# A change to a kernel

A Trainium2 kernel in raw Bass. Each change is traced through the code before it is run; then its result is given, and at the end why.

## The inputs

From the reference program:

~~~python
kernel_name = 'mk_lm_tower_d1_tok_ids1024_r4_b682ab'
~~~

The reference program's inputs, by name, type and shape:

~~~text
x: int32 [4, 1024]
L0_tok_projection: float32 [50257, 256]
L0_attn_W_qkv: float32 [256, 768]
L0_attn_b_qkv: float32 [768]
L0_attn_W_proj: float32 [256, 256]
L0_attn_b_proj: float32 [256]
L0_ffn_W1: float32 [1024, 256]
L0_ffn_b1: float32 [1024]
L0_ffn_W2: float32 [256, 1024]
L0_ffn_b2: float32 [256]
~~~

## The kernel

This version passes the check below. Parts that the changes do not touch are left out, as marked.

~~~python
import concourse.bass as bass
from concourse import mybir
from contextlib import ExitStack
F32 = mybir.dt.float32
BF16 = mybir.dt.bfloat16
I32 = mybir.dt.int32
ALU = mybir.AluOpType
ACT = mybir.ActivationFunctionType
AX = mybir.AxisListType
B, N, D = 4, 1024, 256
H, HD = 16, 16
HID = 4 * D
P = 128
NT = N // P
DT = D // P
HT = HID // P
HPT = P // HD
GH = 4
NG = H // GH
SLOTS = NG * NT
HALF = 512
TERMS = 6
GUARD = TERMS * HD
EPS = 1e-5
LIMIT = 20.0
QB = 127.0
MAGIC = 1.5 * 2.0 ** 23
K_RUNS = [(0, 3), (3, 2), (5, 1)]
Q_PART = [0, 0, 0, 1, 1, 2]
CONSTANTS = 18
FRO2, FRO, K_SUM, K_MAX, X_SUM, Q_SUM, DENOM, TWICE, CONST, SHIFT = range(10)
def table(*rows):
    items = {s: [] for s in range(SLOTS)}
    for name, arg, s in rows:
        items[s].append((name, arg))
    return items
def preparation(stats, norm, xT, q, k, v, xsum, sq, sk, diag, qrow, stat, fold, split):
    return table(("gather", 0, 0), ("stats", 0, stats), ("norm", 0, norm),
                 *[("xT", u, xT[u]) for u in range(4)],
                 *[("q", u, q[u]) for u in range(4)],
                 *[("k", u, k[u]) for u in range(4)],
                 ("xsum", 0, xsum), *[("sq", i, sq[i]) for i in range(DT)],
                 *[("sk", i, sk[i]) for i in range(DT)], ("diag", 0, diag),
                 ("qrow", 0, qrow), ("qrow", 1, qrow), ("stat", 0, stat[0]), ("stat", 1, stat[1]),
                 ("fold", 0, fold),
                 *[("split", which, split[n]) for n, which in enumerate(SPLITS)],
                 *[("v", u, v[u]) for u in range(4)])
def feed_forwards(proj, rstd, xq, xqT, up, gelu, gq, gT, down, store):
    rows = [("load", 0, 0), ("rstd", 0, rstd)]
    for t in range(NT):
        rows += [("down", t, down[t]), ("gT", t, gT[t]), ("gq", t, gq[t]), ("up", t, up[t]),
                 ("xqT", t, xqT[t]), ("xq", t, xq[t]), ("proj", t, proj[t])]
    rows.sort(key=lambda row: row[2])
    for tiles, s in gelu:
        rows.append(("gelu", tiles, s))
    return table(*rows, ("store", 0, store))
SPLITS = [("k", 0), ("q", 0), ("k", 1), ("q", 1)]
W_ITEMS = table(("wabs", 0, 21), ("wsum", 0, 22), ("wsum", 1, 22), ("tern", 0, 23), ("tern", 1, 25),
                ("wT", 0, 25), ("wT", 1, 25), ("wT", 2, 28), ("wT", 3, 28))
W_NAMES = ("wabs", "wsum", "tern", "wT")
R_ITEMS = preparation(stats=3, norm=4, xT=(5, 6, 7, 8), q=(9, 10, 11, 12), k=(16, 16, 16, 16),
                      v=(22, 22, 22, 22), xsum=9, sq=(13, 14), sk=(17, 18), diag=18, qrow=19,
                      stat=(19, 20), fold=21, split=(22, 24, 26, 28))
F_ITEMS = feed_forwards(proj=(5, 5, 6, 6, 7, 7, 8, 8), rstd=9, xq=(10, 11, 12, 13, 16, 17, 18, 19),
                        xqT=(11, 12, 13, 14, 17, 18, 19, 20), up=(12, 13, 14, 15, 18, 19, 20, 21),
                        gelu=((range(0, 4), 16), (range(4, 8), 22)),
                        gq=(17, 18, 19, 20, 23, 24, 25, 26), gT=(18, 19, 20, 21, 24, 25, 26, 27),
                        down=(19, 20, 21, 22, 25, 26, 27, 28), store=29)
PRE_ITEMS = table(("gather", 0, 0), ("stats", 0, 0), ("norm", 0, 0), *[("xT", u, 0) for u in range(4)],
                  ("q", 0, 1), ("k", 0, 1), ("xsum", 0, 1), ("q", 1, 1), ("k", 1, 1), ("q", 2, 1), ("sq", 0, 1),
                  ("k", 2, 1), ("sk", 0, 1), ("q", 3, 1), ("k", 3, 1), ("sq", 1, 1), ("sk", 1, 1),
                  ("diag", 0, 1), ("qrow", 0, 2), ("qrow", 1, 2), ("stat", 0, 2), ("stat", 1, 2),
                  ("fold", 0, 2), *[("split", which, 3) for which in SPLITS],
                  *[("v", u, 4) for u in range(4)])
TAIL_ITEMS = table(*[("proj", t, 0) for t in range(NT)], ("rstd", 0, 0),
                   *[(name, range(t, t + 1) if name == "gelu" else t, n + 2)
                     for n in range(-1, NT + 2)
                     for name, t in (("xq", n + 1), ("gT", n - 2), ("up", n), ("gelu", n),
                                     ("xqT", n + 1), ("gq", n - 1), ("down", n - 2)) if 0 <= t < NT],
                   ("store", 0, SLOTS - 1))
UNITS_OF = {"proj": 1, "xqT": 1, "up": 2, "gT": 1, "down": 1,
            "wsum": 1, "wT": 1, "xT": 1, "q": 1, "k": 1, "v": 1, "qrow": 1, "stat": 1}
def plan(*tables):
    items, first, n = [], {}, 0
    for s in range(SLOTS):
        here = [it for table in tables for it in table[s]]
        for it in here:
            if it[0] in UNITS_OF:
                first[it] = n
                n += UNITS_OF[it[0]]
        items.append(here)
    return items, first, n
ALONE, FIRST = plan(PRE_ITEMS), plan(R_ITEMS, W_ITEMS)
BOTH, LAST, TAIL = plan(R_ITEMS, F_ITEMS), plan(F_ITEMS), plan(TAIL_ITEMS)
# ... lines 95 to 97 left out
def rounds(b):
    return b * BOTH[2] + (BASE_1 - BOTH[2])
def units_before(kind, slot):
    return sum(UNITS_OF.get(it[0], 0) for s in range(slot) for it in kind[0][s])
def starts(b, n):
    return isinstance(b, int) and b == n
def pass_wait(eng, sem):
    eng.sem_inc(sem, 1)
class Chain:
    def __init__(self, eng, sem, base):
        self.eng, self.sem, self.base, self.n = eng, sem, base, 0
    def inc(self, ins):
        ins.then_inc(self.sem, 1)
        self.n += 1
    def wait(self):
        self.eng.wait_ge(self.sem, self.base + self.n)
F_STEPS = 2 * NT - 1 + 1 + 6 * NT + 5 * NT
R_STEPS = 51
def block_kernel(nc, x, table, w_qkv, b_qkv, w_proj, b_proj, w1, b1, w2, b2, out):
# ... lines 117 to 119 left out
    with ctx:
        def sb(name, shape, dt=F32):
            return ctx.enter_context(nc.sbuf_tensor(name, shape, dt))
        def sem(name):
            return ctx.enter_context(nc.semaphore(name))
        parts_dram = nc.dram_tensor("parts_dram", (2, H, 3, HD, N), BF16, kind="Internal").ap()
        sums_dram = nc.dram_tensor("sums_dram", (GH, N), F32, kind="Internal").ap()
        inv_dram = nc.dram_tensor("inv_dram", (GH, N), F32, kind="Internal").ap()
# ... lines 128 to 150 left out
        xT = sb("xT", [P, DT, N])
# ... lines 152 to 154 left out
        diag = work[:, 0:N].rearrange("p (c n) -> p c n", c=8)
        absq = work[:, N:3 * N].rearrange("p (i n) -> p i n", i=DT)
        part = work[:, N:4 * N].bitcast(BF16).rearrange("p (r c n) -> p r c n", r=2, c=3)
        stat = sb("stat", [P, 8])
# ... lines 159 to 169 left out
        top_parts = sb("top_parts", [P, P], BF16)
        vn = sb("vn", [P, NT, D])
        qh = [sb(f"qh{i}", [P, GH, N], BF16) for i in range(2)]
        kh = [sb(f"kh{i}", [P, GH, N], BF16) for i in range(2)]
        vs = [sb(f"vs{i}", [P, NT, GH, 32]) for i in range(2)]
        probs = sb("probs", [P, 2, GH, N])
        o_sb = sb("o_sb", [P, N])
        o_div = sb("o_div", [P, N])
# ... lines 178 to 187 left out
        xq = sb("xq", [P, 2, D], BF16)
        xqT = sb("xqT", [P, 2, DT, P], BF16)
        hid = sb("hid", [P, 4, HID])
        gq = sb("gq", [P, 2, HID], BF16)
# ... lines 192 to 196 left out
        s_ps = ctx.enter_context(nc.psum_tensor("s_ps", [P, 2, 2, HALF], F32))
        o_ps = ctx.enter_context(nc.psum_tensor("o_ps", [P, 2, HALF], F32))
        m_ps = ctx.enter_context(nc.psum_tensor("m_ps", [P, 2, HALF], F32))
# ... lines 200 to 203 left out
        setup_step = sem("setup_step")
# ... lines 205 to 221 left out
        part_out = [sem(f"part_out{i}") for i in range(2)]
# ... lines 223 to 255 left out
            def one_round(b, kind, base, attention=True):
                items, first, _ = kind
                for s in range(SLOTS):
                    if attention:
                        slot(b, s, kind)
                    for it in items[s]:
                        items_of(it, b, base, first)
# ... lines 263 to 271 left out
        def _(pe):
            def setup():
                pe.wait_ge(w_in, 16 * 4)
                pe.wait_ge(const_step, CONSTANTS)
            def items_of(it, b, base, first):
                name, arg = it
# ... lines 278 to 281 left out
                bank = m_ps[:, local % 2, :]
                beta = b + 1 if name in ("xT", "q", "k", "v", "qrow", "stat") else b - 1
                needs = {"q": ("xT", 3), "k": ("xT", 3), "v": ("xT", 3), "up": ("xqT", arg),
                         "down": ("gT", arg)}.get(name)
                pe.wait_ge(unit_free, base + max(local - 1, first[needs] + 1 if needs else 0))
                if name == "wsum":
                    pe.wait_ge(setup_step, arg + 1)
                    nc.tensor.matmul(bank[:, 0:1], ones[:], w_abs[:, arg:arg + 1],
                                     start=True, stop=True).then_inc(unit_full, 1)
                elif name == "wT":
                    w, c = arg // 2, arg % 2
                    pe.wait_ge(setup_step, 6 if w == 0 else 8)
                    tiles = bank.bitcast(BF16).rearrange("p (j n) -> p j n", n=P)
                    for j in range(8):
                        if w == 0:
                            src = w1_bf[:, j * D + c * P:j * D + (c + 1) * P]
                        else:
                            src = w2_bf[:, c * HID + j * P:c * HID + (j + 1) * P]
# ... lines 300 to 372 left out
            def pv_half(b, s, half):
                g, j = s // NT, s % NT
                for hh in range(GH):
                    last = nc.tensor.matmul(o_ps[32 * hh:32 * hh + 32, half, :],
                                            vs[g % 2][:, j, hh, :],
                                            probs[:, s % 2, hh, half * HALF:(half + 1) * HALF],
                                            start=(j == 0), stop=(j == NT - 1))
                if half == 1:
                    last.then_inc(pv_done, 1)
            def pv_waits(b, s):
                g, j = s // NT, s % NT
                pe.wait_ge(exp_done, (b * SLOTS + s + 1) * GH)
                if j == 0:
                    pe.wait_ge(v_staged, b * NG + g + 1)
                    if g > 0 or not (starts(b, 0)):
                        pe.wait_ge(o_read, b * NG + g)
# ... lines 389 to 410 left out
            def slot(b, s, kind):
                g, j = s // NT, s % NT
                before_b = b * BOTH[2] + (BASE_1 - BOTH[2]) if not starts(b, 0) else BASE_0
                if s == 0:
                    pe.wait_ge(fold_ready, b + 1)
                    pass_wait(pe, passed_pe)
                    pe_wide["now"] = pe.value_load(wide[0:1, 0:1], min_val=0, max_val=1)
                    row_maxima(b, 0, before_b)
                if j == 0:
                    pe.wait_ge(staged[g % 2], (b * 2 + g // 2 + 1) * 16 * 9)
                    pe.wait_ge(guard_set, b * NG + g + 1)
                for hh in range(GH):
                    n = GH * s + hh
                    if n >= 2 or not (starts(b, 0)):
                        pe.wait_ge(exp_done, b * SLOTS * GH + n - 1)
                    for half in range(2):
                        last = nc.tensor.matmul(s_ps[:, n % 2, half, :],
                                                kh[g % 2][:, hh, j * P:(j + 1) * P],
                                                qh[g % 2][:, hh, half * HALF:(half + 1) * HALF],
                                                start=True, stop=True)
                    last.then_inc(s_full, 1)
                    if hh in (1, 2) and (s > 0 or not starts(b, 0)):
                        before = (b, s - 1) if s > 0 else (b - 1, SLOTS - 1)
                        if hh == 1:
                            pv_waits(*before)
                        pv_half(*before, hh - 1)
                if j == 0 and g + 1 < NG:
                    row_maxima(b, g + 1, before_b + units_before(kind, s))
            def close():
                pv_waits(B - 1, SLOTS - 1)
                pv_half(B - 1, SLOTS - 1, 0)
                pv_half(B - 1, SLOTS - 1, 1)
            run(setup, items_of, slot, close, pe)
        @block.scalar
        def _(act):
            def setup():
                act.dma_start(wqkv[:], w_qkv.rearrange("(k p) n -> p k n", p=P)).then_inc(w_in, 16)
                act.dma_start(wp[:], w_proj.rearrange("(k p) n -> p k n", p=P)).then_inc(w_in, 16)
                act.dma_start(bqk[:, 0:2], b_qkv[0:D].rearrange("(i p) -> p i", p=P),
                              allow_slow_non_contiguous=True).then_inc(w_in, 16)
                act.dma_start(bqk[:, 2:4], b_qkv[D:2 * D].rearrange("(i p) -> p i", p=P),
                              allow_slow_non_contiguous=True).then_inc(w_in, 16)
            def items_of(it, b, base, first):
                name, arg = it
                if name == "diag":
                    beta = b + 1
                    act.wait_ge(unit_free, base + first[("k", 3)] + 1)
                    if not starts(beta, 0):
                        for ring in range(2):
                            act.wait_ge(part_out[ring], beta * 2 * 3 * 16)
                    nc.scalar.activation(absq[:].rearrange("p i n -> p (i n)"),
                                         qk[:, 0, :, :].rearrange("p i n -> p (i n)"), ACT.Abs)\
                        .then_inc(absq_ready, 1)
                elif name == "gelu":
                    for t in arg:
                        act.wait_ge(unit_free, base + first[("up", t)] + 2)
                        nc.scalar.activation(hid[:, t % 4, :], hid[:, t % 4, :], ACT.Gelu).then_inc(gelu_done, 1)
            def slot(b, s, kind):
                for hh in range(GH):
                    n = GH * s + hh
                    act.wait_ge(s_full, b * SLOTS * GH + n + 1)
                    if hh == 0 and (s >= 2 or not (starts(b, 0))):
                        act.wait_ge(pv_done, b * SLOTS + s - 1)
                    nc.scalar.activation(probs[:, s % 2, hh, :],
                                         s_ps[:, n % 2, :, :].rearrange("p a n -> p (a n)"),
                                         ACT.Exp).then_inc(exp_done, 1)
            run(setup, items_of, slot, lambda: None, act)
        @block.sync
        def _(sp):
            def setup():
                sp.dma_start(idx_n[:], x_v[0]).then_inc(idx_n_in, 16)
                sp.dma_start(w1_raw.rearrange("p (j d) -> p j d", d=D),
                             w1.rearrange("(j p) d -> p j d", p=P)).then_inc(ffw_in, 16)
                sp.dma_start(w2_raw.rearrange("p (c n) -> p c n", n=HID),
                             w2.rearrange("(c p) n -> p c n", p=P)).then_inc(ffw_in, 16)
                for r in range(2):
                    sp.dma_start(bv[:, r, :], b_qkv[2 * D:3 * D].partition_broadcast(P)).then_inc(rows_in, 16)
                sp.dma_start(bp[:], b_proj.partition_broadcast(P)).then_inc(rows_in, 16)
                sp.dma_start(b1_row[:], b1.partition_broadcast(P)).then_inc(rows_in, 16)
                sp.dma_start(b2_row[:], b2.partition_broadcast(P)).then_inc(rows_in, 16)
            def stage(b, g):
                later = g >= 2 or not (starts(b, 0))
                if later:
                    sp.wait_ge(s_full, (b * NG + g - 1) * NT * GH)
                if g == 0:
                    for ring in range(2):
                        sp.wait_ge(part_out[ring], (b + 1) * 2 * 3 * 16)
                hs = slice(g * GH, (g + 1) * GH)
                for t0, n in K_RUNS:
                    sp.dma_start(kh[g % 2][t0 * HD:(t0 + n) * HD, :, :],
                                 parts_dram[1, hs, 0:n, :, :].rearrange("h c d n -> (c d) h n"))\
                      .then_inc(staged[g % 2], 16)
                for t, c in enumerate(Q_PART):
                    sp.dma_start(qh[g % 2][t * HD:(t + 1) * HD, :, :],
                                 parts_dram[0, hs, c, :, :].rearrange("h d n -> d h n"))\
                      .then_inc(staged[g % 2], 16)
            def invert(b, g):
                n = b * NG + g + 1
                sp.wait_ge(o_read, n)
                sp.dma_start(sums_dram, o_sb[HD:P:32, :]).then_inc(sums_out, 16)
                sp.wait_ge(sums_out, n * 16)
                sp.dma_start(sums[:], sums_dram.rearrange("h (a c) -> (h a) c", c=GH * N // P))\
# ... lines 513 to 520 left out
            def attn_rows(b, g):
                sp.wait_ge(o_norm, b * NG + g + 1)
                if g == 0 and not starts(b, 0):
                    sp.wait_ge(unit_full, last_proj(b))
                for hh in range(GH):
                    r = (g % 2) * GH * HD + hh * HD
                    sp.dma_start(attn[r:r + HD, g // 2, :], o_sb[32 * hh:32 * hh + HD, :])\
                      .then_inc(attn_in, 16)
            def last_proj(b):
                kind = LAST if isinstance(b, int) else BOTH
                return rounds(b) + kind[1][("proj", NT - 1)] + 1
            def items_of(it, b, base, first):
# ... lines 533 to 540 left out
                elif name == "split":
# ... lines 542 to 546 left out
                    if n == 0 and not (starts(b, -1)):
                        for ring in range(2):
                            sp.wait_ge(staged[ring], beta * 2 * 16 * 9)
                    for c in range(3):
                        sp.dma_start(parts_dram[w, i * HPT:(i + 1) * HPT, c, :, :], part[:, n % 2, c, :])\
                          .then_inc(part_out[n % 2], 16)
                    if n == 3:
                        stage(beta, 0)
                elif name == "store":
                    beta = b - 1
                    sp.wait_ge(unit_free, base + first[("down", NT - 1)] + 1)
                    sp.dma_start(out_v[beta], h2[:]).then_inc(out_done, 16)
            def slot(b, s, kind):
                g = s // NT
                if s % NT == 0:
                    if g + 1 < NG:
                        stage(b, g + 1)
                elif s % NT == 1:
                    if s > 1:
                        before = b, g - 1
                    elif not starts(b, 0):
                        before = b - 1, NG - 1
                    else:
                        return
                    invert(*before)
                    attn_rows(*before)
            def close():
                invert(B - 1, NG - 1)
                attn_rows(B - 1, NG - 1)
# ... lines 576 to 578 left out
        def _(pool):
            def setup():
                pool.wait_ge(idx_n_in, 16)
                gather(xn, idx_n, xn_in)
                step = Chain(pool, const_step, 0)
                step.inc(nc.gpsimd.memset(ones[:], 1.0))
                step.inc(nc.gpsimd.memset(ident[:], 0.0))
                step.inc(nc.gpsimd.memset(head_mask[:], 0.0))
                step.inc(nc.gpsimd.memset(guard_mask[:], 0.0))
                step.inc(nc.gpsimd.memset(half_c[:], 0.5))
                step.wait()
                step.inc(nc.gpsimd.affine_select(out=ident[:], in_=ident[:], compare_op=ALU.not_equal,
                                                 fill=1.0, base=0, pattern=[[-1, P]],
                                                 channel_multiplier=1))
                step.inc(nc.gpsimd.affine_select(out=guard_mask[:], in_=guard_mask[:],
                                                 compare_op=ALU.not_equal, fill=1.0, base=-GUARD,
                                                 pattern=[[-1, 3]], channel_multiplier=1))
                step.inc(nc.gpsimd.affine_select(out=head_mask[:, 0:HPT], in_=ones[:, 0:HPT],
                                                 compare_op=ALU.is_ge, fill=0.0, base=0,
                                                 pattern=[[-HD, HPT]], channel_multiplier=1))
                step.wait()
                step.inc(nc.gpsimd.affine_select(out=head_mask[:, 0:HPT], in_=head_mask[:, 0:HPT],
                                                 compare_op=ALU.is_ge, fill=0.0, base=HD - 1,
                                                 pattern=[[HD, HPT]], channel_multiplier=-1))
                step.inc(nc.gpsimd.tensor_copy(ident_bf[:], ident[:]))
                step.wait()
                step.inc(nc.gpsimd.memset(kh[0][GUARD:P, :, :], 1.0))
                step.inc(nc.gpsimd.memset(kh[1][GUARD:P, :, :], 1.0))
                step.wait()
                for i in range(2):
                    step.inc(nc.gpsimd.memset(vs[i][:], 0.0))
                step.inc(nc.gpsimd.memset(o_div[:], 1.0))
                step.inc(nc.gpsimd.memset(top_parts[:], 0.0))
                step.wait()
                for i in range(2):
                    step.inc(nc.gpsimd.memset(vs[i][:, :, :, HD:HD + 1], 1.0))
                step.wait()
            def gather(dst, idx, sem_in):
                pass_wait(pool, passed_pool)
                for t in range(NT):
                    nc.gpsimd.indirect_dma_start(
                        out=dst[:, t, :], out_offset=None, in_=table,
                        in_offset=bass.IndirectOffsetOnAxis(ap=idx[:, t:t + 1], axis=0)).then_inc(sem_in, 16)
            def root(var, root_out, sem_var, sem_root, beta):
                pool.wait_ge(sem_var, beta + 1)
                pass_wait(pool, passed_pool)
                nc.gpsimd.tensor_scalar(root_out[:], var, EPS, None, ALU.add).then_inc(sem_root, 1)
                pool.wait_ge(sem_root, 2 * beta + 1)
                nc.gpsimd.tensor_tensor(root_out[:], root_out[:], half_c[:, 0:NT], ALU.pow).then_inc(sem_root, 1)
            def items_of(it, b, base, first):
                name, arg = it
                if name == "gather" and not starts(b, -1):
                    beta = b + 1
                    pool.wait_ge(idx_n_in, (beta + 1) * 16)
                    pool.wait_ge(absq_ready, beta)
                    gather(xn, idx_n, xn_in)
                elif name == "stats":
                    beta = b + 1
                    root(mv[:, :, 1], sd, r_var, r_sd, beta)
                elif it == ("stat", 0):
                    beta = b + 1
                    pool.wait_ge(fro_sq, beta + 1)
                    nc.gpsimd.tensor_tensor(st[:, FRO, :], st[:, FRO2, :], half_c[:, 0:H], ALU.pow)\
                        .then_inc(fro_ready, 1)
                elif name == "split":
                    n, beta = SPLITS.index(arg), b + 1
                    pool.wait_ge(two_parts, beta * 4 + n + 1)
                    nc.gpsimd.tensor_tensor(part[:, n % 2, 2, :], rest, part[:, n % 2, 1, :],
                                            ALU.subtract).then_inc(part_ready, 1)
                elif name == "v" and arg == 3:
                    pool.wait_ge(unit_free, base + first[it] + 1)
                    stage(b + 1, 0)
                elif name == "load":
                    beta = b - 1
                    pool.wait_ge(idx_f_in, (beta + 1) * 16)
                    if not (starts(b, 1)):
                        pool.wait_ge(out_done, beta * 16)
                    gather(h2, idx_f, h2_in)
                    pool.wait_ge(h2_in, (beta + 1) * 16 * NT)
                    if starts(b, 1):
                        pool.wait_ge(rows_in, 16 * 5)
                    nc.gpsimd.tensor_tensor(h2[:], h2[:], bp[:].unsqueeze(1).to_broadcast([P, NT, D]),
                                            ALU.add).then_inc(h2_base, 1)
                elif name == "rstd":
                    root(mv2[:, :, 1], sd2, f_var, f_sd, b - 1)
                elif name == "xq":
                    pool.wait_ge(xq_ready, (b - 1) * NT + arg + 1)
                    nc.gpsimd.tensor_tensor(h2[:, arg, :], h2[:, arg, :], b2_row[:], ALU.add).then_inc(h2_b2, 1)
            def stage(b, g):
                if g >= 2 or not starts(b, 0):
                    pool.wait_ge(pv_done, (b * NG + g - 1) * NT)
                pass_wait(pool, passed_pool)
                nc.gpsimd.tensor_copy(vs[g % 2][:, :, :, 0:HD],
                                      vn[:, :, g * GH * HD:(g + 1) * GH * HD]
                                      .rearrange("p t (h d) -> p t h d", d=HD)).then_inc(v_staged, 1)
            def normalise(b, g):
                pool.wait_ge(inv_in, (b * NG + g + 1) * 16 * GH)
                nc.gpsimd.tensor_tensor(o_sb[:], o_sb[:], o_div[:], ALU.mult).then_inc(o_norm, 1)
            def slot(b, s, kind):
                g = s // NT
                if s % NT == (1 if s < NT else 0) and g + 1 < NG:
                    stage(b, g + 1)
                elif s % NT == 2:
                    if s > 2:
                        normalise(b, g - 1)
                    elif not starts(b, 0):
                        normalise(b - 1, NG - 1)
            def close():
                normalise(B - 1, NG - 1)
            run(setup, items_of, slot, close, pool)
        @block.vector
        def _(dve):
            V = nc.vector
            def setup():
                dve.wait_ge(w_in, 64)
                dve.wait_ge(rows_in, 16 * 5)
                dve.wait_ge(const_step, CONSTANTS)
            chains = {}
            def items_of(it, b, base, first):
                name, arg = it
                bank = None
# ... lines 700 to 712 left out
            def weights(it, base, first, bank):
                name, arg = it
                raws, terns = (w1_raw, w2_raw), (w1_bf, w2_bf)
                if name == "wabs":
                    dve.wait_ge(ffw_in, 32)
                    for w in range(2):
                        V.tensor_reduce(w_abs[:, w:w + 1], raws[w], AX.X, ALU.add,
                                        apply_absolute_value=True).then_inc(setup_step, 1)
                elif name == "wsum":
                    V.tensor_scalar(w_scale[:, arg:arg + 1], bank[:, 0:1], 1.0 / (HID * D), EPS,
                                    ALU.mult, ALU.max).then_inc(unit_free, 1)
                    if arg == 1:
                        dve.wait_ge(unit_free, base + first[it] + 1)
                        for c, half in enumerate((0.5, -0.5)):
                            V.tensor_scalar(w_half[:, 2 * c:2 * c + 2], w_scale[:], half, None, ALU.mult)\
                             .then_inc(setup_step, 1)
                elif name == "tern":
                    dve.wait_ge(setup_step, 4 + 2 * arg)
                    V.tensor_scalar(terns[arg], raws[arg], w_half[:, 2 + arg:3 + arg], None, ALU.is_lt)\
                     .then_inc(setup_step, 1)
                    dve.wait_ge(setup_step, 5 + 2 * arg)
                    V.scalar_tensor_tensor(out=terns[arg], in0=raws[arg], scalar=w_half[:, arg:arg + 1],
                                           in1=terns[arg], op0=ALU.is_gt, op1=ALU.subtract)\
                     .then_inc(setup_step, 1)
                elif arg < 2:
                    V.tensor_copy(w1T[:, arg, :], bank.bitcast(BF16)).then_inc(unit_free, 1)
                else:
# ... lines 740 to 743 left out
            def prepare(it, beta, base, first, bank, step):
                name, arg = it
                if name == "stats":
                    dve.wait_ge(xn_in, (beta + 1) * 16 * NT)
                    for t in range(NT):
                        step.inc(V.bn_stats(bst[:, t, :], xn[:, t, :]))
                    step.wait()
                    pass_wait(dve, passed_dve)
                    for t in range(NT):
                        last = V.bn_aggr(mv[:, t, :], bst[:, t, :])
                    last.then_inc(r_var, 1)
                elif name == "norm":
                    dve.wait_ge(r_sd, 2 * (beta + 1))
                    step.inc(V.reciprocal(sd[:], sd[:]))
                    step.wait()
                    for t in range(NT):
                        last = V.tensor_scalar(xn[:, t, :], xn[:, t, :], mv[:, t, 0:1], sd[:, t:t + 1],
                                               ALU.subtract, ALU.mult)
                    last.then_inc(xn_ready, 1)
                elif name == "xT":
                    dh, tg = arg // 2, arg % 2
                    V.tensor_copy(xT[:, dh, tg * HALF:(tg + 1) * HALF], bank).then_inc(unit_free, 1)
                elif name == "xsum":
                    dve.wait_ge(unit_free, base + first[("xT", 3)] + 1)
                    for dh in range(DT):
                        step.inc(V.tensor_reduce(pair[:, dh:dh + 1], xT[:, dh, :], AX.X, ALU.add,
                                                 apply_absolute_value=True))
                    step.wait()
                    step.inc(V.tensor_tensor(stat[:, 6:7], pair[:, 0:1], pair[:, 1:2], ALU.max))
                elif name in ("q", "k"):
# ... lines 774 to 783 left out
                elif name == "sq":
                    dve.wait_ge(unit_free, base + first[("q", 2 * arg + 1)] + 1)
                    step.wait()
                    step.inc(V.tensor_tensor_reduce(out=rest, in0=qk[:, 0, arg, :], in1=qk[:, 0, arg, :],
                                                    scale=1.0, scalar=0.0, op0=ALU.mult, op1=ALU.add,
# ... lines 789 to 795 left out
                elif name == "diag":
                    step.wait()
                    for c in range(4):
                        last = V.tensor_scalar(diag[:, c, :], ident[:], stat[:, c:c + 1], None, ALU.mult)
                    last.then_inc(diag_ready, 1)
                elif name == "qrow":
# ... lines 802 to 804 left out
                    if arg == 1:
                        dve.wait_ge(unit_free, base + first[it] + 1)
                        step.wait()
                        for c in range(4, 8):
                            last = V.tensor_scalar(diag[:, c, :], ident[:], stat[:, c:c + 1], None, ALU.mult)
                        last.then_inc(diag_ready, 1)
                elif name == "stat":
# ... lines 812 to 815 left out
                    else:
# ... lines 817 to 819 left out
                        V.tensor_reduce(st[:, Q_SUM, :].rearrange("p (i r) -> p i r", i=DT),
                                        rows[:, :, 0:HPT, :], AX.X, ALU.max).then_inc(unit_free, 1)
                elif name == "fold":
                    fold(beta, base, first, step)
                elif name == "split":
# ... lines 825 to 827 left out
                    if n >= 2:
                        dve.wait_ge(part_out[n % 2], (beta * 2 + 1) * 3 * 16)
                    if which == "q":
                        step.inc(V.tensor_scalar(src, src, scol[:, i:i + 1], None, ALU.mult))
                        step.wait()
                    step.inc(V.tensor_copy(part[:, n % 2, 0, :], src))
                    step.wait()
                    if n:
                        dve.wait_ge(part_ready, beta * 4 + n)
                    step.inc(V.tensor_tensor(rest, src, part[:, n % 2, 0, :], ALU.subtract))
                    step.wait()
                    V.tensor_copy(part[:, n % 2, 1, :], rest).then_inc(two_parts, 1)
                    if n == 3:
                        assert step.n == R_STEPS, step.n
                        set_guard(beta, 0)
            def fold(beta, base, first, step):
                def op(ins):
                    step.inc(ins)
                    step.wait()
                dve.wait_ge(unit_free, base + first[("stat", 1)] + 1)
                dve.wait_ge(fro_ready, beta + 1)
                op(V.tensor_scalar(st[:, DENOM, :], st[:, FRO, :], st[:, X_SUM, 0:1], None, ALU.mult))
                op(V.reciprocal(st[:, DENOM, :], st[:, DENOM, :]))
                step.inc(V.tensor_scalar(st[:, TWICE, :], st[:, DENOM, :], 2.0, None, ALU.mult))
                step.inc(V.tensor_tensor(st[:, SHIFT, :], st[:, Q_SUM, :], st[:, K_MAX, :], ALU.mult))
                step.inc(V.tensor_tensor(st[:, K_SUM, :], st[:, K_SUM, :], st[:, K_SUM, :], ALU.mult))
                op(V.tensor_tensor(st[:, Q_SUM, :], st[:, Q_SUM, :], st[:, Q_SUM, :], ALU.mult))
                step.inc(V.tensor_tensor(st[:, SHIFT, :], st[:, SHIFT, :], st[:, TWICE, :], ALU.mult))
                op(V.tensor_tensor(st[:, CONST, :], st[:, Q_SUM, :], st[:, K_SUM, :], ALU.add))
                op(V.tensor_reduce(bound[:], st[:, SHIFT, :], AX.X, ALU.max))
                step.inc(V.tensor_scalar(wide[:], bound[:], LIMIT, None, ALU.is_gt))
                op(V.scalar_tensor_tensor(out=st[:, CONST, :], in0=st[:, CONST, :], scalar=-1.0,
                                          in1=st[:, DENOM, :], op0=ALU.mult, op1=ALU.mult))
                op(V.tensor_tensor(st[:, SHIFT, :], st[:, SHIFT, :], st[:, CONST, :], ALU.add))
                op(V.tensor_tensor(gtmp[:], st[:, CONST, :], st[:, SHIFT, :], ALU.subtract))
                op(V.tensor_copy(gpart[:, 0, :], gtmp[:]))
                op(V.tensor_tensor(gtmp[:], gtmp[:], gpart[:, 0, :], ALU.subtract))
                op(V.tensor_copy(gpart[:, 1, :], gtmp[:]))
                op(V.tensor_tensor(gpart[:, 2, :], gtmp[:], gpart[:, 1, :], ALU.subtract))
                op(V.tensor_scalar(gsel[:], gpart[:, 0, :], guard_mask[:, 0:1], None, ALU.mult))
                op(V.scalar_tensor_tensor(out=gsel[:], in0=gpart[:, 1, :], scalar=guard_mask[:, 1:2],
                                          in1=gsel[:], op0=ALU.mult, op1=ALU.add))
                op(V.tensor_tensor(smul[:], head_mask[:, 0:HPT].unsqueeze(1).to_broadcast([P, DT, HPT]),
                                   st[:, TWICE, :].rearrange("p (i h) -> p i h", i=DT), ALU.mult))
                op(V.tensor_reduce(scol[:], smul[:], AX.X, ALU.add))
                if not starts(beta, 0):
                    dve.wait_ge(guard_set, beta * NG)
                V.scalar_tensor_tensor(out=gw[:], in0=gpart[:, 2, :], scalar=guard_mask[:, 2:3],
                                       in1=gsel[:], op0=ALU.mult, op1=ALU.add).then_inc(fold_ready, 1)
            def quantise(step, src, scales, w, dst, ready):
                def op(ins):
                    step.inc(ins)
                    step.wait()
                op(V.tensor_reduce(scales[:, 0:1], src, AX.X, ALU.max, apply_absolute_value=True))
                op(V.tensor_scalar(scales[:, 1:2], scales[:, 0:1], EPS, 1.0 / QB, ALU.max, ALU.mult))
                op(V.reciprocal(scales[:, 2:3], scales[:, 1:2]))
                step.inc(V.tensor_scalar(scales[:, 3:4], scales[:, 1:2], w_scale[:, w:w + 1], None, ALU.mult))
                op(V.tensor_scalar(src, src, scales[:, 2:3], MAGIC, ALU.mult, ALU.add))
                V.tensor_scalar(dst, src, -MAGIC, QB, ALU.add, ALU.min).then_inc(ready, 1)
            def feed_forward(it, beta, base, first, bank, step):
                name, t = it
                if name == "proj":
# ... lines 890 to 893 left out
                    step.inc(V.bn_stats(bst2[:, t, :], h2[:, t, :]))
                    step.wait()
                    pass_wait(dve, passed_dve)
                    aggr = V.bn_aggr(mv2[:, t, :], bst2[:, t, :])
# ... lines 898 to 904 left out
                elif name == "xq":
                    step.wait()
                    step.inc(V.tensor_scalar(xf[:], h2[:, t, :], mv2[:, t, 0:1], sd2[:, t:t + 1],
                                             ALU.subtract, ALU.mult))
                    step.wait()
                    quantise(step, xf[:], sx[:, t, :], 0, xq[:, t % 2, :], xq_ready)
                elif name == "xqT":
                    V.tensor_copy(xqT[:, t % 2, :, :].rearrange("p k n -> p (k n)"),
                                  bank.bitcast(BF16)[:, 0:D]).then_inc(unit_free, 1)
                elif name == "up":
                    step.wait()
                    for c in range(2):
                        u = base + first[it] + c
# ... lines 918 to 928 left out
                elif name == "down":
                    step.wait()
                    dve.wait_ge(h2_b2, beta * NT + t + 1)
                    V.scalar_tensor_tensor(out=h2[:, t, :], in0=bank[:, 0:D], scalar=sg[:, t, 3:4],
# ... lines 933 to 936 left out
            def take_o(b, g):
                dve.wait_ge(pv_done, b * SLOTS + (g + 1) * NT)
                if g > 0 or not starts(b, 0):
                    dve.wait_ge(attn_in, (b * NG + g) * 16 * GH)
                V.tensor_copy(o_sb[:], o_ps[:].rearrange("p a n -> p (a n)")).then_inc(o_read, 1)
            def invert(b, g):
                dve.wait_ge(sums_in, (b * NG + g + 1) * 16)
                V.reciprocal(sums[:], sums[:]).then_inc(sums_inv, 1)
            def set_guard(b, g):
                later = g >= 2 or not starts(b, 0)
                if g == 0:
                    dve.wait_ge(fold_ready, b + 1)
                if later:
                    dve.wait_ge(s_full, (b * NG + g - 1) * NT * GH)
                for hh in range(GH):
                    last = V.tensor_scalar(qh[g % 2][GUARD:P, hh, :], kh[g % 2][GUARD:P, hh, :],
                                           gw[GUARD:P, g * GH + hh:g * GH + hh + 1], None, ALU.mult)
                last.then_inc(guard_set, 1)
# ... lines 955 to 986 left out
            def slot(b, s, kind):
                g = s // NT
                if s % NT == 0:
                    if s == 0:
                        dve.wait_ge(fold_ready, b + 1)
                        pass_wait(dve, passed_dve)
                        dve_wide["now"] = dve.value_load(wide[0:1, 0:1], min_val=0, max_val=1)
                        row_maxima(b, 0)
                    if s > 0:
                        take_o(b, g - 1)
                    elif not starts(b, 0):
                        take_o(b - 1, NG - 1)
                    if g + 1 < NG:
                        set_guard(b, g + 1)
                        row_maxima(b, g + 1)
                elif s % NT == 2:
                    if s > 2:
                        invert(b, g - 1)
                    elif not starts(b, 0):
                        invert(b - 1, NG - 1)
            def close():
                take_o(B - 1, NG - 1)
                invert(B - 1, NG - 1)
            run(setup, items_of, slot, close, dve)
_INS = ["x", "L0_tok_projection", "L0_attn_W_qkv", "L0_attn_b_qkv", "L0_attn_W_proj",
        "L0_attn_b_proj", "L0_ffn_W1", "L0_ffn_b1", "L0_ffn_W2", "L0_ffn_b2"]
def kernel(**inputs):
# ... lines 1014 to 1018 left out
    for name in _INS:
        a = np.ascontiguousarray(inputs[name])
        arrays[f"in_{name}"] = a
        args.append(nc.dram_tensor(f"in_{name}", a.shape, mybir.dt.from_np(a.dtype), kind="ExternalInput").ap())
    out = nc.dram_tensor("out_h", (B, N, D), F32, kind="ExternalOutput").ap()
# ... lines 1024 to 1027 left out
~~~

## The check

Each version is built for the chip and then run in the instruction-level simulator with its race detector on. The run must end, and the outputs must be finite and agree with the reference within bounds. A version can fail by a data race, a semaphore race, a deadlock, NaN or inf, wrong values, a read of memory that it has not written, or a refusal by the build. The simulator fills memory that was never written with NaN and refuses most reads of bytes that still belong to an earlier tile.

## Change 1, to the kernel above

~~~diff
--- before.py
+++ after.py
@@ -27,14 +27,15 @@
 MAGIC = 1.5 * 2.0 ** 23
 K_RUNS = [(0, 3), (3, 2), (5, 1)]
 Q_PART = [0, 0, 0, 1, 1, 2]
-CONSTANTS = 18
+FILLS = 8
+CONSTANTS = 10
 FRO2, FRO, K_SUM, K_MAX, X_SUM, Q_SUM, DENOM, TWICE, CONST, SHIFT = range(10)
 def table(*rows):
     items = {s: [] for s in range(SLOTS)}
     for name, arg, s in rows:
         items[s].append((name, arg))
     return items
-def preparation(stats, norm, xT, q, k, v, xsum, sq, sk, diag, qrow, stat, fold, split):
+def preparation(stats, norm, xT, q, k, v, xsum, sq, sk, diag, qrow, stat, fold, split, stage):
     return table(("gather", 0, 0), ("stats", 0, stats), ("norm", 0, norm),
                  *[("xT", u, xT[u]) for u in range(4)],
                  *[("q", u, q[u]) for u in range(4)],
@@ -43,10 +44,10 @@
                  *[("sk", i, sk[i]) for i in range(DT)], ("diag", 0, diag),
                  ("qrow", 0, qrow), ("qrow", 1, qrow), ("stat", 0, stat[0]), ("stat", 1, stat[1]),
                  ("fold", 0, fold),
-                 *[("split", which, split[n]) for n, which in enumerate(SPLITS)],
+                 *[("split", which, split[n]) for n, which in enumerate(SPLITS)], ("stage", 0, stage),
                  *[("v", u, v[u]) for u in range(4)])
-def feed_forwards(proj, rstd, xq, xqT, up, gelu, gq, gT, down, store):
-    rows = [("load", 0, 0), ("rstd", 0, rstd)]
+def feed_forwards(load, base, proj, rstd, xq, xqT, up, gelu, gq, gT, down, store):
+    rows = [("load", 0, load), ("base", 0, base), ("rstd", 0, rstd)]
     for t in range(NT):
         rows += [("down", t, down[t]), ("gT", t, gT[t]), ("gq", t, gq[t]), ("up", t, up[t]),
                  ("xqT", t, xqT[t]), ("xq", t, xq[t]), ("proj", t, proj[t])]
@@ -60,8 +61,8 @@
 W_NAMES = ("wabs", "wsum", "tern", "wT")
 R_ITEMS = preparation(stats=3, norm=4, xT=(5, 6, 7, 8), q=(9, 10, 11, 12), k=(16, 16, 16, 16),
                       v=(22, 22, 22, 22), xsum=9, sq=(13, 14), sk=(17, 18), diag=18, qrow=19,
-                      stat=(19, 20), fold=21, split=(22, 24, 26, 28))
-F_ITEMS = feed_forwards(proj=(5, 5, 6, 6, 7, 7, 8, 8), rstd=9, xq=(10, 11, 12, 13, 16, 17, 18, 19),
+                      stat=(19, 20), fold=21, split=(22, 24, 28, 30), stage=26)
+F_ITEMS = feed_forwards(load=1, base=4, proj=(5, 5, 6, 6, 7, 7, 8, 8), rstd=9, xq=(10, 11, 12, 13, 16, 17, 18, 19),
                         xqT=(11, 12, 13, 14, 17, 18, 19, 20), up=(12, 13, 14, 15, 18, 19, 20, 21),
                         gelu=((range(0, 4), 16), (range(4, 8), 22)),
                         gq=(17, 18, 19, 20, 23, 24, 25, 26), gT=(18, 19, 20, 21, 24, 25, 26, 27),
@@ -70,9 +71,9 @@
                   ("q", 0, 1), ("k", 0, 1), ("xsum", 0, 1), ("q", 1, 1), ("k", 1, 1), ("q", 2, 1), ("sq", 0, 1),
                   ("k", 2, 1), ("sk", 0, 1), ("q", 3, 1), ("k", 3, 1), ("sq", 1, 1), ("sk", 1, 1),
                   ("diag", 0, 1), ("qrow", 0, 2), ("qrow", 1, 2), ("stat", 0, 2), ("stat", 1, 2),
-                  ("fold", 0, 2), *[("split", which, 3) for which in SPLITS],
-                  *[("v", u, 4) for u in range(4)])
-TAIL_ITEMS = table(*[("proj", t, 0) for t in range(NT)], ("rstd", 0, 0),
+                  ("fold", 0, 2), ("split", SPLITS[0], 3), ("split", SPLITS[1], 3), ("stage", 0, 3),
+                  *[("v", u, 3) for u in range(4)], ("split", SPLITS[2], 4), ("split", SPLITS[3], 4))
+TAIL_ITEMS = table(("base", 0, 0), *[("proj", t, 0) for t in range(NT)], ("rstd", 0, 0),
                    *[(name, range(t, t + 1) if name == "gelu" else t, n + 2)
                      for n in range(-1, NT + 2)
                      for name, t in (("xq", n + 1), ("gT", n - 2), ("up", n), ("gelu", n),
@@ -285,12 +286,12 @@
                          "down": ("gT", arg)}.get(name)
                 pe.wait_ge(unit_free, base + max(local - 1, first[needs] + 1 if needs else 0))
                 if name == "wsum":
-                    pe.wait_ge(setup_step, arg + 1)
+                    pe.wait_ge(setup_step, FILLS + arg + 1)
                     nc.tensor.matmul(bank[:, 0:1], ones[:], w_abs[:, arg:arg + 1],
                                      start=True, stop=True).then_inc(unit_full, 1)
                 elif name == "wT":
                     w, c = arg // 2, arg % 2
-                    pe.wait_ge(setup_step, 6 if w == 0 else 8)
+                    pe.wait_ge(setup_step, FILLS + 6 + 2 * w)
                     tiles = bank.bitcast(BF16).rearrange("p (j n) -> p j n", n=P)
                     for j in range(8):
                         if w == 0:
@@ -492,9 +493,9 @@
                 later = g >= 2 or not (starts(b, 0))
                 if later:
                     sp.wait_ge(s_full, (b * NG + g - 1) * NT * GH)
-                if g == 0:
+                if g % 2 == 0:
                     for ring in range(2):
-                        sp.wait_ge(part_out[ring], (b + 1) * 2 * 3 * 16)
+                        sp.wait_ge(part_out[ring], (b * 2 + g // 2 + 1) * 3 * 16)
                 hs = slice(g * GH, (g + 1) * GH)
                 for t0, n in K_RUNS:
                     sp.dma_start(kh[g % 2][t0 * HD:(t0 + n) * HD, :, :],
@@ -550,18 +551,17 @@
                     for c in range(3):
                         sp.dma_start(parts_dram[w, i * HPT:(i + 1) * HPT, c, :, :], part[:, n % 2, c, :])\
                           .then_inc(part_out[n % 2], 16)
-                    if n == 3:
-                        stage(beta, 0)
+                elif name == "stage":
+                    stage(b + 1, 0)
                 elif name == "store":
                     beta = b - 1
                     sp.wait_ge(unit_free, base + first[("down", NT - 1)] + 1)
                     sp.dma_start(out_v[beta], h2[:]).then_inc(out_done, 16)
             def slot(b, s, kind):
                 g = s // NT
-                if s % NT == 0:
+                if s % NT == 1:
                     if g + 1 < NG:
                         stage(b, g + 1)
-                elif s % NT == 1:
                     if s > 1:
                         before = b, g - 1
                     elif not starts(b, 0):
@@ -602,17 +602,6 @@
                                                  pattern=[[HD, HPT]], channel_multiplier=-1))
                 step.inc(nc.gpsimd.tensor_copy(ident_bf[:], ident[:]))
                 step.wait()
-                step.inc(nc.gpsimd.memset(kh[0][GUARD:P, :, :], 1.0))
-                step.inc(nc.gpsimd.memset(kh[1][GUARD:P, :, :], 1.0))
-                step.wait()
-                for i in range(2):
-                    step.inc(nc.gpsimd.memset(vs[i][:], 0.0))
-                step.inc(nc.gpsimd.memset(o_div[:], 1.0))
-                step.inc(nc.gpsimd.memset(top_parts[:], 0.0))
-                step.wait()
-                for i in range(2):
-                    step.inc(nc.gpsimd.memset(vs[i][:, :, :, HD:HD + 1], 1.0))
-                step.wait()
             def gather(dst, idx, sem_in):
                 pass_wait(pool, passed_pool)
                 for t in range(NT):
@@ -646,6 +635,8 @@
                     nc.gpsimd.tensor_tensor(part[:, n % 2, 2, :], rest, part[:, n % 2, 1, :],
                                             ALU.subtract).then_inc(part_ready, 1)
                 elif name == "v" and arg == 3:
+                    if starts(b, -1):
+                        pool.wait_ge(setup_step, FILLS)
                     pool.wait_ge(unit_free, base + first[it] + 1)
                     stage(b + 1, 0)
                 elif name == "load":
@@ -654,6 +645,8 @@
                     if not (starts(b, 1)):
                         pool.wait_ge(out_done, beta * 16)
                     gather(h2, idx_f, h2_in)
+                elif name == "base":
+                    beta = b - 1
                     pool.wait_ge(h2_in, (beta + 1) * 16 * NT)
                     if starts(b, 1):
                         pool.wait_ge(rows_in, 16 * 5)
@@ -676,10 +669,10 @@
                 nc.gpsimd.tensor_tensor(o_sb[:], o_sb[:], o_div[:], ALU.mult).then_inc(o_norm, 1)
             def slot(b, s, kind):
                 g = s // NT
-                if s % NT == (1 if s < NT else 0) and g + 1 < NG:
-                    stage(b, g + 1)
-                elif s % NT == 2:
-                    if s > 2:
+                if s % NT == 1:
+                    if g + 1 < NG:
+                        stage(b, g + 1)
+                    if s > 1:
                         normalise(b, g - 1)
                     elif not starts(b, 0):
                         normalise(b - 1, NG - 1)
@@ -690,6 +683,16 @@
         def _(dve):
             V = nc.vector
             def setup():
+                step = Chain(dve, setup_step, 0)
+                for i in range(2):
+                    step.inc(V.memset(kh[i][GUARD:P, :, :], 1.0))
+                    step.inc(V.memset(vs[i][:], 0.0))
+                step.inc(V.memset(o_div[:], 1.0))
+                step.inc(V.memset(top_parts[:], 0.0))
+                step.wait()
+                for i in range(2):
+                    step.inc(V.memset(vs[i][:, :, :, HD:HD + 1], 1.0))
+                step.wait()
                 dve.wait_ge(w_in, 64)
                 dve.wait_ge(rows_in, 16 * 5)
                 dve.wait_ge(const_step, CONSTANTS)
@@ -727,10 +730,10 @@
                             V.tensor_scalar(w_half[:, 2 * c:2 * c + 2], w_scale[:], half, None, ALU.mult)\
                              .then_inc(setup_step, 1)
                 elif name == "tern":
-                    dve.wait_ge(setup_step, 4 + 2 * arg)
+                    dve.wait_ge(setup_step, FILLS + 4 + 2 * arg)
                     V.tensor_scalar(terns[arg], raws[arg], w_half[:, 2 + arg:3 + arg], None, ALU.is_lt)\
                      .then_inc(setup_step, 1)
-                    dve.wait_ge(setup_step, 5 + 2 * arg)
+                    dve.wait_ge(setup_step, FILLS + 5 + 2 * arg)
                     V.scalar_tensor_tensor(out=terns[arg], in0=raws[arg], scalar=w_half[:, arg:arg + 1],
                                            in1=terns[arg], op0=ALU.is_gt, op1=ALU.subtract)\
                      .then_inc(setup_step, 1)
@@ -839,7 +842,8 @@
                     V.tensor_copy(part[:, n % 2, 1, :], rest).then_inc(two_parts, 1)
                     if n == 3:
                         assert step.n == R_STEPS, step.n
-                        set_guard(beta, 0)
+                elif name == "stage":
+                    set_guard(beta, 0)
             def fold(beta, base, first, step):
                 def op(ins):
                     step.inc(ins)
~~~

### Trace

1. The hunks, in order.
- Constants: `FILLS = 8` is new, and `CONSTANTS` goes from 18 to 10.
- Tables: a new item `("stage", 0, …)` at slot 26. Splits move to 22, 24, 28, 30. `load` moves to slot 1, and a new `base` sits at slot 4. `rstd=9` is kept. PRE and TAIL follow.
- PE: the `setup_step` thresholds shift by `FILLS`.
- SP: `stage` waits `part_out` at every even g. Item `stage` replaces the call after split 3, and the slot call to `stage` moves from `s % NT == 0` to 1.
- Pool: the fills of `kh`, `vs`, `o_div` and `top_parts` leave. The last `v` item waits for `setup_step` in the first round. `load` is cut in two at `base`. `normalise` moves from `s % NT == 2` to 1.
- DVE: the fills arrive on `setup_step`, thresholds shift, and `set_guard(beta, 0)` moves to item `stage`.

2. Do the counts agree? Pool `const_step` now has 5 memsets, 3 selects, then 1 select and 1 copy: 10. DVE fills give 2 + 2 + 1 + 1 = 6, then 2: 8. `wabs` takes `setup_step` to 10 and `w_half` to 12 = `FILLS + 4`. `tern` 0 reaches 14 and `tern` 1 reaches 16, and `wT` waits for 14 and 16. All match.

3. Are the moved fills ordered before their readers? DVE memsets may write SBUF, and the guard slice starts at partition 96. The 1.0 memset over `vs[..., HD:HD+1]` follows `step.wait()` at 6. Pool's first write into `vs` follows `pool.wait_ge(setup_step, FILLS)`, and PE reads `vs` after `v_staged`. PE reads `kh` guard rows after `guard_set`, which DVE raises past its own waits. `top_parts` is used inside `row_maxima`, partly left out, and PE calls it after `fold_ready`, also past the DVE setup. `o_div` is read by `normalise` after `inv_in`, whose chain starts at `o_read` from DVE. These close.

4. Does early staging read unfinished `parts_dram`? Heads 0 to 7 come from splits 0 and 1, one on each `part_out` ring. For g = 0 the wait is `(2b + 1) * 48`: block 0 needs 48 on each ring, and SP has issued exactly three DMAs there, because splits 2 and 3 follow in its stream. The full count means landed data. For g = 2 the wait is `(2b + 2) * 48`, both splits, in SP slot 9. For g = 1 the earlier wait already covers the data. Overwriting for the next block waits `staged[ring]` at `beta * 2 * 144`, and all four stages of block b are issued by slot 17, before slot 22. At slot 26, `stage(b + 1, 0)` waits for `s_full` of groups 0 to 2, the last readers of `kh[0]`. This closes.

5. Does SP's new order in slot 1 stall? `stage(b, 1)` waits for scores of block b − 1 only, then `invert(b − 1, 3)` needs `o_read` from DVE slot 0. At s = 9, `stage(b, 2)` waits for group 0 scores, and PE needs the result only at s = 16. No cycle there.

6. What does Pool's moved `normalise` wait for? `one_round` calls `slot(b, s, kind)` and then `items_of` for each item in the slot. At Pool slot 9 the call is now `stage(b, 2)` then `normalise(b, 0)`, which does `pool.wait_ge(inv_in, (b * NG + g + 1) * 16 * GH)`. For b = 1 that is (4 + 0 + 1) * 64 = 320. Those increments come from SP's `invert(1, 0)`, which reloads the reciprocals into `o_div`. SP's tail (513 to 520) is left out, but the reciprocal is `V.reciprocal(sums[:], sums[:]).then_inc(sums_inv, 1)`, and DVE reaches it at `s % NT == 2`: slot 10. So Pool stands in slot 9 until DVE enters slot 10.

7. Does DVE need anything from Pool before slot 10?
- Boundary s = 1 to 2: DVE items there are only `gather`, `load` and the like, and `stats` is at slot 3. No need.
- Boundary 17 to 18: DVE has `sk`, `xq`, `xqT`, `gq`; `h2_b2` is needed only by `down` from slot 19, and the tiles of that first group get it at Pool slots 10 to 13. No need.
- Boundary 25 to 26: split 1 at slot 24 needs `part_ready` from split 0 at Pool slot 22. DVE invert at 26 precedes its items. No need.
- Boundary 9 to 10: `rstd` is in slot 9. Pool's part is `root(mv2[:, :, 1], sd2, f_var, f_sd, b - 1)`, which raises `f_sd` and runs among the items of slot 9, after `normalise`.

8. Does DVE wait for `f_sd` in slot 9? Lines 898 to 904 of `feed_forward`, left out, stand between the `proj` statistics and `xq`. The printed `xq` body uses `sd2[:, t:t + 1]` as a multiplier, with `step.wait()` and no `f_sd` wait. `root` leaves a square root (exponent `half_c` = 0.5), so a reciprocal of `sd2` must come between, and `F_STEPS` has a lone `+ 1` for it. The matching `norm` item waits `r_sd` and then calls `V.reciprocal(sd[:], sd[:])`. `proj` ends at slot 8 and feeds `f_var`, so waiting inside it would be circular. The `rstd` item at slot 9 is the remaining place.

9. Follow block 1. In slot 9, DVE takes `rstd` and waits for `f_sd`. Pool has not reached its `rstd`; it waits for `inv_in` ≥ 320. SP, in `invert(1, 0)`, needs `sums_inv`, which DVE raises at slot 10. DVE → Pool → SP → DVE is a cycle. In the version before, Pool did `rstd` at slot 9 and `normalise` at slot 10, so `f_sd` was raised first. Block 0 uses `FIRST`, with no `rstd`, and passes slot 9.

10. Remaining places. The split of `load` and `base` keeps the `h2_in` wait before the add, and `base` at slot 4 precedes `proj` at 5. The dispatch of the new names on DVE (700 to 712) is left out. `set_guard(beta, 0)` waits for `fold_ready` itself.

11. Weighing: the fills and the staging order close. The moved `normalise` in front of `rstd` forms a cycle in the first round that has both attention and feed-forward, on any timing. The forecast is a hang at block 1, slot 9, resting on the `f_sd` wait that the printed lines place in DVE's `rstd`.

Verdict before the run: it deadlocks (chance of passing: 9 in 100).

### Result

The version deadlocked.

~~~text
DeadlockException: Deadlock detected!
simulate(): machine quiescent with 7 timeline(s) still parked — deadlock:
  Core 0: PL waits for SP, SP waits for DVE, DVE waits for PL.
  The program has branches, so an instruction said to be still to come may never run.
  Core 0: PL is stuck at I-7323 (TensorTensor, kernel.py:669): inv_in (Sem140) is 256 and must be >= 320. SP I-6774 (DMACopy, kernel.py:520) adds 16 on each pass of its loop, and SP is stuck in that loop at I-6826; 35 more instructions would add to it.
  Core 0: SP is stuck at I-6826 (DMACopy, kernel.py:516): sums_inv (Sem138) is 4 and must be >= 5. DVE I-9263 (Reciprocal, kernel.py:948) adds 1 on each pass of its loop, and DVE is stuck in that loop at I-9682; 8 more instructions would add to it.
  Core 0: DVE is stuck at I-9682 (Reciprocal, kernel.py:908): f_sd (Sem146) is 0 and must be >= 2. PL I-7326 (TensorScalarPtr, kernel.py:614) would add 1, but comes 2 instructions after I-7323, where PL is stuck; 5 more instructions would add to it.
  Core 0: PE is stuck at I-12406 (FusedRegOps, just before kernel.py:350): unit_free (Sem106) is 59 and must be >= 60. DVE I-9313 (TensorCopy, kernel.py:768) adds 1 on each pass of its loop, and DVE is stuck in that loop at I-9682; 163 more instructions would add to it.
  Core 0: ACT is stuck at I-5834 (RegisterAlu, just before kernel.py:475): s_full (Sem132) is 176 and must be >= 177. PE I-1596 (Matmult, kernel.py:428) adds 1 on each pass of its loop, and PE is stuck in that loop at I-12406; 255 more instructions would add to it.
~~~

## Trying a fix

Steps 6 to 9 found it: PL holds inv_in 256 of 320, SP sums_inv 4 of 5, DVE f_sd 0 of 2. The repair must raise sums_inv before DVE's rstd; moving DVE's invert to slot 1 does so and keeps Pool's new order.

~~~diff
--- before.py
+++ after.py
@@ -1004,6 +1004,6 @@
                         set_guard(b, g + 1)
                         row_maxima(b, g + 1)
-                elif s % NT == 2:
-                    if s > 2:
+                elif s % NT == 1:
+                    if s > 1:
                         invert(b, g - 1)
                     elif not starts(b, 0):
~~~

DVE slot 9 now inverts before its items, so SP can fill o_div and Pool can reach rstd. The new wait on sums_in needs o_read from DVE slot 8, finished scores and, at slot 25, split 1 from slot 24, all earlier. At slot 1, Pool still normalises before load, which likely needs indices from SP. Semaphore counts stay. Left-out lines and later rounds, never reached so far, are the remaining risk. Chance of passing: 88 in 100.

The patched version passed the check.

The run confirms that the patched version ends and passes; it was not run on a chip. The patch cures the fault and keeps Pool's new order. It gives up the overlap of DVE's slot 9 items with SP's round trip for the sums. "The repair must raise sums_inv before DVE's rstd" is too strong: Pool's `normalise` after its `rstd` also breaks this cycle. The role of SP's `load` was a guess at left-out lines.

## Why change 1 failed

The rule comes from the code's in-order streams: a wait placed ahead of an item must not depend on an engine that is itself waiting for that item. `one_round` runs `slot` before the items. The earlier kernel called `normalise` one slot later, so `rstd` was already behind it. A chip would hang too: the Trainium skill's debugging page lists an unsatisfiable set of semaphore waits as a cause of hangs, and its PSUM page calls the Pool and Vector queues strict FIFO.

The trace in hindsight. The forecast was right, and by the real cause. Steps 6, 8 and 9 decided it. Step 5's claim that PE needs the result of `stage(b, 2)` only at s = 16 passes over PE's printed call `row_maxima(b, g + 1, ...)` at s = 8, whose body is left out. Step 8 inferred DVE's `f_sd` wait from left-out lines; the message's Reciprocal confirms it. Step 3 rested partly on left-out `row_maxima`, and step 10 left the dispatch of the new names open; the deadlock does not settle the first. For the second, `s_full` at 176 puts PE past the `guard_set` wait of block 1's slot 8, which it could not reach unless DVE had run the `stage` items. The patched version leaves both places as they are and passed.

To carry over. When a wait moves to an earlier slot on one engine, list the items that now come after it on that engine, and check whether any engine in the awaited chain needs one of them before the point at which it signals.
